# A change to a kernel

A Trainium2 kernel in raw Bass. Each change is traced through the code before it is run; then its result is given, and at the end why.

## The inputs

From the reference program:

~~~python
kernel_name = 'mk_sandwich_d1_jaxref_r8_8b87e7'
~~~

The reference program's inputs, by name, type and shape:

~~~text
L0_attn_hidden_states: float32 [2, 512, 512]
L0_attn_Wq_a: float32 [512, 192]
L0_attn_q_a_ln_w: float32 [192]
L0_attn_Wq_b: float32 [192, 6144]
L0_attn_Wkv_a: float32 [512, 128]
L0_attn_kv_a_ln_w: float32 [64]
L0_attn_Wkv_b: float32 [64, 8192]
L0_attn_Wo: float32 [4096, 512]
L0_ffn_w1q: float32 [1376, 128]
L0_ffn_a1: float32 [2, 512]
L0_ffn_b1: float32 [1376, 2]
L0_ffn_w3q: float32 [1376, 128]
L0_ffn_a3: float32 [2, 512]
L0_ffn_b3: float32 [1376, 2]
L0_ffn_w2q: float32 [512, 344]
L0_ffn_a2: float32 [2, 1376]
L0_ffn_b2: float32 [512, 2]
~~~

## The kernel

This version passes the check below. Parts that the changes do not touch are left out, as marked.

~~~python
import concourse.bass as bass
from concourse import mybir
import numpy as np
F32 = mybir.dt.float32
F32R = mybir.dt.float32r
ALU = mybir.AluOpType
ACT = mybir.ActivationFunctionType
AX = mybir.AxisListType
P = 128
BATCH, SEQ, D = 2, 512, 512
TOK = BATCH * SEQ
TB = TOK // P
QB = SEQ // P
DC = D // P
H, PAIRS = 32, 16
RQ, RKV = 192, 64
NOPE, ROPE, VD = 128, 64, 128
HR = ROPE // 2
LAT = RQ + RKV + ROPE
SCALE = float(NOPE + ROPE) ** -0.5
LN_EPS, RMS_EPS = 1e-5, 1e-6
BIG = 3.0e38
XB = 5
GATE, UP = (5, 6, 0), (7, 2, 1)
YB = (4, 5, 6)
TQ = (XB, 4)
UNITS = 2 * QB
RING = (0, 1, 2, 0, 1, 2, 0, 1, 2, 0, 1, 2, 0, 1, 2, 1)
BACK = [next(d for d in range(1, 17) if RING[k - d] == RING[k]) for k in range(16)]
PU = BATCH * UNITS
WARM = 18
EARLY = {4: ((0, 7, 0),), 5: ((1, 7, 1),), 6: ((2, 7, 2),), 7: ((3, 7, 3), (4, 6, 0)), 10: ((5, 2, 0),)}
NE = 6
HID, RANK = 1376, 2
FOLD = 4
W2C = HID // FOLD
RT = (W2C + P - 1) // P
RROWS = [min(P, W2C - P * r) for r in range(RT)]
SQ_COLS = 2 * 2 * P + 2 * RKV + 2 * 2 * ROPE
SV_COLS = 2 * RKV + 2 * D
LORA_SCALE = 0.5
CST_BYTES = 4 * (3 * SEQ + 8)
class Semaphores(dict):
    __getattr__ = dict.__getitem__
class Map:
    def __init__(self, nc, start, end):
        self.nc, self.at, self.end = nc, start, end
    def take(self, name, shape, dt=F32):
        t = self.nc.alloc_sbuf_tensor_at(name, shape, dt, offset=self.at)
        self.at += (4 * int(np.prod(shape[1:])) + 31) // 32 * 32
        assert self.at <= self.end, (name, self.at, self.end)
        return t
def build(nc, x_d, wa_d, lnw_d, cst_d, kcs_d, sq_d, sv_d, w13_d, bs_d, a13_d, a2_d, w2_d, b2_d, out_d):
    rinv_d = nc.dram_tensor("rinv_scratch", [2, QB, P], F32, kind="Internal").ap()
    wvo_d = nc.dram_tensor("wvo_scratch", [PAIRS, P, D], F32, kind="Internal").ap()
    top = nc.sbuf_usable_end // 32 * 32
    start = (nc.sbuf_base + 63) // 64 * 64
    keep = Map(nc, start, top)
    ident = keep.take("ident", [P, P])
    keep_eps = keep.take("eps", [P, 8])
    cst = keep.take("cst", [P, 3 * SEQ + 8])
    ot = keep.take("ot", [P, TB, PAIRS, P])
    late = keep.at
    mask = cst[:, 0:SEQ]
    cos1 = cst[:, SEQ:2 * SEQ]
    sin1 = cst[:, 2 * SEQ:3 * SEQ]
# ... lines 67 to 116 left out
    x1 = pro.take("x1", [P, TB, D])
# ... lines 118 to 130 left out
    bs = nc.alloc_sbuf_tensor_at("bs", [P, HID], F32, offset=start + 4 * P + 32)
    ffn = Map(nc, start + 4 * P + 32 + CST_BYTES, late)
    w13_hi = ffn.take("w13_hi", [P, 2, HID], F32R)
    w13_lo = ffn.take("w13_lo", [P, 2, HID], F32R)
    bs_s = ffn.take("bs_s", [P, HID], F32R)
    xf_hi = ffn.take("xf_hi", [P, TOK], F32R)
    xf_lo = ffn.take("xf_lo", [P, TOK], F32R)
    b2 = ffn.take("b2", [P, D])
    a2 = ffn.take("a2", [P, RT, FOLD, 32])
    b2_s = ffn.take("b2_s", [P, D], F32R)
    l2 = ffn.take("l2", [P, 2, SEQ], F32R)
    sg = ffn.take("sg", [P, 2, SEQ])
    ff2 = Map(nc, top - 4 * 2 * PAIRS * D, top)
    gu = ff2.take("gu", [P, 8, SEQ])
    fs = ff2.take("fs", [P, 2, RT, SEQ])
    fs_hi = ff2.take("fs_hi", [P, 2, RT, SEQ], F32R)
    fs_lo = ff2.take("fs_lo", [P, 2, RT, SEQ], F32R)
    ff3 = Map(nc, late, late + 28 * 1024)
    wd = ff3.take("wd", [P, RT, D])
    wd_hi = ff3.take("wd_hi", [P, RT, D], F32R)
    wd_lo = ff3.take("wd_lo", [P, RT, D], F32R)
    z2 = ff3.take("z2", [P, 2, D])
    yo = ff3.take("yo", [P, 2, D])
    st3 = ff3.take("st3", [P, 2, 16])
    bank = [nc.alloc_psum_tensor(f"bank{i}", [P, 512], F32) for i in range(8)]
    def slot(q):
        return (15, 14, 13, 12, 11, 10, 5, 4, 3, 2, 9, 8, 7, 6, 1, 0)[q]
    def absorbed(w):
        return bank[6 if isinstance(w, int) and w == 0 else XB]
    def product(t):
        return t % 2 if t else 6
    def sems(phase, words):
        return Semaphores((n, nc.alloc_semaphore(f"{phase}_{n}")) for n in words.split())
    f = sems("first", """eps_set table_set stats_made_raw ident_zero ident_made wa_in lnw_in cst_in kcs_in stats_made std_made rstd_made xn_made
        x_turned xt_hi_made xt_split wa_hi_made wa_split lat_made squares_summed std_rms_made rstd_rms_made
        q_scaled q_doubled qn_made krot_parts kvn_made kt1_made qk_turned qk_hi_made qk_split""")
    rope = lambda k: sq[:, SQ_COLS - 4 * ROPE:SQ_COLS].rearrange("p (k h n) -> p k h n", k=2, h=2)[:, k]
    sve_in = [nc.alloc_semaphore(f"sve_in{j}") for j in range(NE)]
    early_out = [nc.alloc_semaphore(f"early_out{j}") for j in range(NE)]
    x_in = [nc.alloc_semaphore(f"x_in{t}") for t in range(TB)]
    a = sems("attention", """sq_in sv_in wq_made wq_hi_made wq_split rope_hi_made rope_lo_made rope_split q_made q_rotated pe_added qt_hi_made qt_split
        s_made s_masked exp_made p_turned p_moved o_made rinv_made r_made r_moved r_out r_in o_scaled
        wvo_made wvo_moved wvo_out""")
    c = sems("projection", """xn2_made wv_in0 wv_in1 wv_in2 wv_copied wv_hi_made wv_split o_hi_made o_split o_used x1_in w13_in bs_in a13_in
        dve_step std1_made z_made std2_made fold_made dots_raw dots_made lt_zero y_turned xt2_moved lp_hi_made lp_split""")
    g = sems("forward", """wd_in b2_in a2_in w_hi_made w_split xf_hi_made xf_split bs_hi_made bs_split bs_fixed wd_hi_made wd_split
        gate_made up_made silu_made gu_made la_made fold_added fs_hi_made fs_split l2_hi_made l2_split
        b2_hi_made b2_lo_made b2_split y_made moments_raw moments_made std_made rstd_made shift_made z_made out_made
        out_sent0 out_sent1""")
    xb = x_d.rearrange("b (t p) d -> (b t) p d", p=P)
    ob = out_d.rearrange("b (t p) d -> (b t) p d", p=P)
    block = nc.Block()
    with block:
        @block.sync
        def _(sp):
            sp.dma_start(xa[:, 0, :], xb[0]).then_inc(x_in[0], 16)
            sp.dma_start(wa[:, :, :], wa_d).then_inc(f.wa_in, 16)
            for t in range(1, 4):
                sp.dma_start(xa[:, t, :], xb[t]).then_inc(x_in[t], 16)
            sp.dma_start(lnw[:, :], lnw_d).then_inc(f.lnw_in, 16)
            sp.dma_start(kcs[:, :, :, :], kcs_d).then_inc(f.kcs_in, 16)
            for t in range(4, TB):
                sp.dma_start(xa[:, t, :], xb[t]).then_inc(x_in[t], 16)
            sp.dma_start(sq[:, :], sq_d[0]).then_inc(a.sq_in, 16)
            sp.dma_start(cst[:, :], cst_d).then_inc(f.cst_in, 16)
            for j in range(NE):
                sp.dma_start(sve[:, j, :], sv_d[j]).then_inc(sve_in[j], 16)
            sp.dma_start(sv[:, :], sv_d[NE]).then_inc(a.sv_in, 16)
            def send_r(m):
                sp.wait_ge(a.r_moved, m + 1)
                sp.dma_start(rinv_d.rearrange("h i q -> (h i) q"), r8).then_inc(a.r_out, 16)
                sp.wait_ge(a.r_out, 16 * (m + 1))
                for h in range(2):
                    sp.dma_start(rsb[RKV * h:RKV * (h + 1), :].rearrange("p (o n) -> p o n", o=1),
                                 rinv_d[h:h + 1].rearrange("h i q -> h (i q)").unsqueeze(0).to_broadcast([RKV, 1, SEQ]))\
                      .then_inc(a.r_in, 16)
            def load_sq(p):
                sp.wait_ge(a.wq_split, p)
                sp.wait_ge(a.rope_split, p)
                sp.dma_start(sq[:, :], sq_d[p]).then_inc(a.sq_in, 16)
            def load_sv(p):
                sp.wait_ge(a.wvo_made, p)
                sp.dma_start(sv[:, :], sv_d[p]).then_inc(a.sv_in, 16)
            def store_wvo(p):
                sp.wait_ge(a.wvo_moved, p + 1)
                sp.dma_start(wvo_d[p], vs[:, :]).then_inc(a.wvo_out, 16)
# ... lines 217 to 233 left out
            for k in range(PAIRS // 2):
                if k == 3:
                    send_r(2 * PAIRS - 2)
                if k >= 3:
                    sp.wait_ge(c.wv_split, 2 * (k - 2))
                if k == PAIRS // 2 - 1:
                    send_r(2 * PAIRS - 1)
                    sp.wait_ge(a.wvo_out, 16 * (PAIRS - NE))
                    for out in early_out:
                        sp.wait_ge(out, 16)
                sp.dma_start(wv_raw[:, k % 3, :, :], wvo_d[2 * k:2 * k + 2].rearrange("a p n -> p a n"))\
                  .then_inc((c.wv_in0, c.wv_in1, c.wv_in2)[k % 3], 16)
            sp.wait_ge(a.o_scaled, 2 * PAIRS)
            sp.dma_start(x1[:, :, :], xb.rearrange("t p d -> p t d")).then_inc(c.x1_in, 16)
            sp.wait_ge(c.wv_split, PAIRS)
            sp.dma_start(a13[:, :, :], a13_d).then_inc(c.a13_in, 16)
            sp.dma_start(w13[:, :, :], w13_d).then_inc(c.w13_in, 16)
            sp.dma_start(bs[:, :], bs_d).then_inc(c.bs_in, 16)
            sp.wait_ge(c.o_used, 2 * TB)
            sp.dma_start(a2[:, :, :, :], a2_d).then_inc(g.a2_in, 16)
            sp.dma_start(b2[:, :], b2_d).then_inc(g.b2_in, 16)
            sp.wait_ge(c.dots_made, TB)
            sp.dma_start(wd[:, :, :], w2_d).then_inc(g.wd_in, 16)
            for t in range(TB):
                sp.wait_ge(g.out_made, t + 1)
                sp.dma_start(ob[t], yo[:, t % 2, :]).then_inc((g.out_sent0, g.out_sent1)[t % 2], 16)
            for sent in (g.out_sent0, g.out_sent1):
                sp.wait_ge(sent, 16 * (TB // 2))
        @block.gpsimd
        def _(pool):
            nc.gpsimd.memset(ident[:, :], 0.0).then_inc(f.ident_zero, 1)
            pool.wait_ge(f.ident_zero, 1)
            nc.gpsimd.affine_select(out=ident[:, :], in_=ident[:, :], compare_op=ALU.not_equal, fill=1.0,
                                    base=0, pattern=[[-1, P]], channel_multiplier=1).then_inc(f.ident_made, 1)
            for k in range(DC):
                pool.wait_ge(f.wa_hi_made, k + 1)
                nc.gpsimd.tensor_tensor(wa_lo[:, k, :], wa[:, k, :], wa_hi[:, k, :].bitcast(F32), ALU.subtract)\
                  .then_inc(f.wa_split, 1)
            def add_rotated(gi, h):
                pool.wait_ge(a.q_rotated, gi + 1)
                nc.gpsimd.tensor_tensor(qrot[RKV:P, h, :], qrot[RKV:P, h, :], qswp[RKV:P, h, :], ALU.add)\
                  .then_inc(a.pe_added, 1)
            def query_lo(gi, b, h, added):
                pool.wait_ge(a.pe_added, added)
                pool.wait_ge(a.qt_hi_made, gi + 1)
                nc.gpsimd.tensor_tensor(qt_lo[:, b, h, P:SEQ], qrot[:, h, P:SEQ], qt_hi[:, b, h, P:SEQ].bitcast(F32), ALU.subtract)\
                  .then_inc(a.qt_split, 1)
            def rope_lo(w):
                pool.wait_ge(a.rope_hi_made, w + 1)
                nc.gpsimd.tensor_tensor(w1_lo[:, :, RKV:P], rope(0), w1_hi[:, :, RKV:P].bitcast(F32), ALU.subtract)\
                  .then_inc(a.rope_lo_made, 1)
                pool.wait_ge(a.rope_lo_made, w + 1)
                nc.gpsimd.tensor_tensor(w2[64:P, :, RKV:P], rope(1)[64:P], w2[64:P, :, RKV:P].bitcast(F32), ALU.subtract)\
                  .then_inc(a.rope_split, 1)
                pool.wait_ge(a.rope_split, w + 1)
            def body(p, last=False):
                for b in (1,) if last else (1, 0):
                    for h in range(2):
                        gi = 4 * p + (2 if b else 4) + h
                        pool.wait_ge(a.qt_split, gi)
                        add_rotated(gi, h)
                        if b and h == 0 and not last:
                            pool.wait_ge(a.pe_added, gi + 1)
                            rope_lo(p + 1)
                        query_lo(gi, b, h, gi + 1)
            for t in range(3, TB + 3):
                if 0 <= t - 3 < TB:
                    u = t - 3
                    pool.wait_ge(f.krot_parts, 3 * (u + 1))
                    nc.gpsimd.tensor_tensor(kvn[:, u, RKV:P], kra[:, u, :], krb[:, u, :], ALU.add).then_inc(f.kvn_made, 1)
                    pool.wait_ge(f.q_scaled, u + 1)
                    nc.gpsimd.tensor_copy(qn[:, u, RQ:2 * P], qn[:, u, P:RQ]).then_inc(f.q_doubled, 1)
# ... lines 306 to 319 left out
            for hf in range(2):
                for r in range(RT):
                    n = RROWS[r]
                    for k in range(1, FOLD):
# ... lines 324 to 327 left out
                        nc.gpsimd.tensor_tensor(fs[0:n, hf, r, :], gu[0:n, at(0), :] if k == 1 else fs[0:n, hf, r, :],
                                                gu[0:n, at(k), :], ALU.add).then_inc(g.fold_added, 1)
        @block.scalar
        def _(act):
            def lat_view(t):
                return bank[2 + t % 2]
            def weights_hi(w, first=False):
                act.wait_ge(a.wq_made, w + 1)
                if not first:
                    act.wait_ge(a.q_made, 4 * w)
                pv = absorbed(w)[:, 0:4 * RKV].rearrange("p (k h n) -> p k h n", k=2, h=2)
                nc.scalar.activation(w1_hi[:, :, RKV:P], rope(0), ACT.Copy)
                nc.scalar.activation(w2[:, :, RKV:P], rope(1), ACT.Copy).then_inc(a.rope_hi_made, 1)
                nc.scalar.activation(w1_hi[:, :, 0:RKV], pv[:, 0], ACT.Copy)
                nc.scalar.activation(w2[:, :, 0:RKV], pv[:, 1], ACT.Copy).then_inc(a.wq_hi_made, 1)
            def query_hi(gi, b, h, s_done=None):
                act.wait_ge(a.pe_added, gi + 1)
                if s_done is not None:
                    act.wait_ge(a.s_made, s_done)
                nc.scalar.activation(qt_hi[:, b, h, P:SEQ], qrot[:, h, P:SEQ], ACT.Copy).then_inc(a.qt_hi_made, 1)
            def exponent(U, k, s_first=False, old=None):
                n = P * (k % QB + 1)
                act.wait_ge(a.s_masked, U + 1)
                if not s_first:
                    act.wait_ge(a.p_turned, U - 3)
                if old is not None:
                    act.wait_ge(a.rinv_made, old)
                nc.scalar.activation(pr[:, k % 4, 0:n], ss[:, RING[k], 0:n], ACT.Exp, bias=negmax[:, k % 8:k % 8 + 1],
                                     scale=-1.0, accum_out=rsum[:, k:k + 1]).then_inc(a.exp_made, 1)
            def move_p(U, k, old=None):
                i, h, b = k % QB, k // QB % 2, k // UNITS
                act.wait_ge(a.p_turned, U + 1)
                if old is not None:
                    act.wait_ge(a.o_made, old)
                nc.scalar.activation(pt[:, b, h, 0:i + 1, i * P:(i + 1) * P],
                                     bank[2 + k % 2][:, 0:(i + 1) * P].rearrange("p (j q) -> p j q", q=P),
                                     ACT.Copy).then_inc(a.p_moved, 1)
            def move_r(m, turned=None, first=False):
                act.wait_ge(a.r_made, m + 1)
                if turned is not None:
                    act.wait_ge(a.p_turned, turned)
                if not first:
                    act.wait_ge(a.o_scaled, m)
                nc.scalar.activation(r8, bank[2][0:2 * QB, 3 * P:], ACT.Copy).then_inc(a.r_moved, 1)
            def split_weights(q):
                act.wait_ge((c.wv_in0, c.wv_in1, c.wv_in2)[q // 2 % 3], 16 * (q // 6 + 1))
                nc.scalar.activation(wv[:, slot(q), 0, :], wv_raw[:, q // 2 % 3, q % 2, :], ACT.Copy)\
                  .then_inc(c.wv_hi_made, 1)
            def split_output(t, hh):
                if t:
                    act.wait_ge(c.o_used, 2 * t + hh - 1)
                if hh:
                    act.wait_ge(a.o_scaled, 2 * PAIRS - (1 if t < QB else 0))
                nc.scalar.activation(o_s[:, hh, 0, :, :], ot[:, t, 8 * hh:8 * hh + 8, :], ACT.Copy)\
                  .then_inc(c.o_hi_made, 1)
            def lora_hi(u):
                act.wait_ge(c.y_turned, u + 1)
                nc.scalar.activation(lx[:, u * P:(u + 1) * P], bank[4][:, 0:P], ACT.Copy,
                                     scale=cst[:, 3 * SEQ:3 * SEQ + 1]).then_inc(c.lp_hi_made, 1)
            def second_deviation(u):
                act.wait_ge(c.dve_step, 9 * u + 7)
                nc.scalar.activation(st2[:, 8:9], st2[:, 7:8], ACT.Sqrt, bias=eps_ln).then_inc(c.std2_made, 1)
            def normalise_sum(u):
                act.wait_ge(c.dve_step, 9 * u + 9)
                if u:
                    act.wait_ge(c.dots_made, u)
                nc.scalar.activation(xn2[:, :], x1[:, u, :], ACT.Identity, scale=st2[:, 11:12],
                                     bias=st2[:, 12:13]).then_inc(c.xn2_made, 1)
            def move_turned(u):
                act.wait_ge(c.y_turned, u + 1)
                nc.scalar.activation(xft[:, u * P:(u + 1) * P], bank[4][:, P:2 * P], ACT.Copy).then_inc(c.xt2_moved, 1)
            def body(p, first=False, last=False):
                for k in range(PU):
                    if last and k == 6:
# ... lines 402 to 433 left out
            def deviation(t):
                act.wait_ge(f.stats_made, t + 1)
                nc.scalar.activation(st1[:, t, 8:9], st1[:, t, 7:8], ACT.Sqrt, bias=eps_ln).then_inc(f.std_made, 1)
            def move_early(t):
                for j, b, _ in EARLY[t]:
                    act.wait_ge(a.wvo_made, j + 1)
                    nc.scalar.activation(early[j], bank[b][:, :], ACT.Copy).then_inc(a.wvo_moved, 1)
            def turned_hi(u):
                act.wait_ge(f.x_turned, u + 1)
                if u >= 4:
                    act.wait_ge(f.lat_made, u - 3)
                nc.scalar.activation(xt_hi[:, u % 4, :, :], bank[u % 2][:, :].rearrange("p (c n) -> p c n", c=DC),
                                     ACT.Copy).then_inc(f.xt_hi_made, 1)
# ... lines 447 to 507 left out
            for t in range(TB + 1):
                if 0 < t < TB:
                    split_output(t, 1)
                if 0 <= t - 1 < TB:
                    u = t - 1
                    act.wait_ge(c.dve_step, 9 * u + 2)
                    nc.scalar.activation(st2[:, 8:9], st2[:, 7:8], ACT.Sqrt, bias=eps_ln).then_inc(c.std1_made, 1)
                    act.wait_ge(c.dve_step, 9 * u + 4)
                    nc.scalar.activation(zb[:, :], bank[product(u)][:, :], ACT.Identity, scale=st2[:, 9:10],
                                         bias=st2[:, 10:11]).then_inc(c.z_made, 1)
                if 0 <= t - 1 < TB:
                    second_deviation(t - 1)
# ... lines 520 to 531 left out
                if t == 5:
                    act.wait_ge(c.o_split, 10)
                    act.wait_ge(c.bs_in, 16)
                    nc.scalar.activation(bs_s[:, :], bs[:, :], ACT.Copy, scale=cst[:, 3 * SEQ + 5:3 * SEQ + 6]).then_inc(g.bs_hi_made, 1)
                    act.wait_ge(c.xt2_moved, QB)
                    nc.scalar.activation(xf_hi[:, 0:SEQ], xft[:, 0:SEQ], ACT.Copy).then_inc(g.xf_hi_made, 1)
            def down_hi(hf, r):
                n = RROWS[r]
                act.wait_ge(g.fold_added, 3 * (3 * hf + r + 1))
                nc.scalar.activation(fs_hi[0:n, hf, r, :], fs[0:n, hf, r, :], ACT.Copy).then_inc(g.fs_hi_made, 1)
            def lora_down_hi(hf):
                act.wait_ge(g.la_made, RT * (hf + 1))
                nc.scalar.activation(l2[:, hf, :], bank[3][:, :], ACT.Copy, scale=LORA_SCALE).then_inc(g.l2_hi_made, 1)
            for hf in range(2):
                for n in range(12):
                    G, rows = 12 * hf + n, RROWS[n // FOLD]
                    act.wait_ge(g.gate_made, G + 1)
                    if G >= 2:
# ... lines 550 to 557 left out
                    if G == 8:
                        move_turned(TB - 1)
                        lora_hi(TB - 1)
                        act.wait_ge(c.xt2_moved, TB)
                        nc.scalar.activation(xf_hi[:, SEQ:TOK], xft[:, SEQ:TOK], ACT.Copy).then_inc(g.xf_hi_made, 1)
                    if G == 12:
                        act.wait_ge(g.wd_in, 16)
                        nc.scalar.activation(wd_hi[:, :, :], wd[:, :, :], ACT.Copy).then_inc(g.wd_hi_made, 1)
                    if n in (7, 11):
                        down_hi(hf, n // FOLD - 1)
                    if G == 13:
                        down_hi(0, RT - 1)
                    if G == 14:
                        lora_down_hi(0)
                    if G == 16:
                        act.wait_ge(g.b2_in, 16)
                        nc.scalar.activation(b2_s[:, :], b2[:, :], ACT.Copy).then_inc(g.b2_hi_made, 1)
            down_hi(1, RT - 1)
            lora_down_hi(1)
            for t in range(TB):
                act.wait_ge(g.moments_made, t + 1)
                nc.scalar.activation(st3[:, t % 2, 8:9], st3[:, t % 2, 7:8], ACT.Sqrt, bias=eps_ln)\
                  .then_inc(g.std_made, 1)
                act.wait_ge(g.shift_made, t + 1)
                nc.scalar.activation(z2[:, t % 2, :], bank[YB[t % 3]][:, :], ACT.Identity, scale=st3[:, t % 2, 9:10],
                                     bias=st3[:, t % 2, 10:11]).then_inc(g.z_made, 1)
        @block.vector
        def _(dve):
            def weights_lo(w):
                dve.wait_ge(a.wq_hi_made, w + 1)
                pv = absorbed(w)[:, 0:4 * RKV].rearrange("p (k h n) -> p k h n", k=2, h=2)
                nc.vector.tensor_tensor(w1_lo[:, :, 0:RKV], pv[:, 0], w1_hi[:, :, 0:RKV].bitcast(F32), ALU.subtract)
                nc.vector.tensor_tensor(w2[64:P, :, 0:RKV], pv[64:P, 1], w2[64:P, :, 0:RKV].bitcast(F32), ALU.subtract)\
                  .then_inc(a.wq_split, 1)
            def rotate_swapped(gi, h, first=False):
                dve.wait_ge(a.q_made, gi + 1)
                if not first:
                    dve.wait_ge(a.pe_added, gi - 1)
                G = bank[6 + h]
                nc.vector.tensor_tensor(qswp[64:96, h, :], G[96:128, :], sin1[96:128, :], ALU.mult)
                nc.vector.tensor_tensor(qswp[96:128, h, :], G[64:96, :], sin1[64:96, :], ALU.mult)
            def rotate_own(gi, h, first=False):
                if not first:
                    dve.wait_ge(a.qt_split, gi - 1)
                    dve.wait_ge(a.s_made, QB * (gi - 2) + 1)
                nc.vector.tensor_tensor(qrot[:, h, :], bank[6 + h][:, :], cos1, ALU.mult).then_inc(a.q_rotated, 1)
            def mask_and_max(U, k, first=False):
                n = P * (k % QB + 1)
                dve.wait_ge(a.s_made, U + 1)
                if BACK[k] == 2 and not first:
                    dve.wait_ge(a.exp_made, U - 1)
                nc.vector.tensor_tensor_reduce(out=ss[:, RING[k], 0:n], in0=bank[k % 2][:, 0:n], in1=mask[:, SEQ - n:SEQ],
                                               scale=-SCALE, scalar=3.4e38, op0=ALU.add, op1=ALU.min,
                                               accum_out=negmax[:, k % 8:k % 8 + 1]).then_inc(a.s_masked, 1)
            def invert(m, b, first=False):
                dve.wait_ge(a.exp_made, UNITS * (m + 1))
                if not first:
                    dve.wait_ge(a.r_made, m)
                nc.vector.reciprocal(rinv, rsum[:, UNITS * b:UNITS * (b + 1)]).then_inc(a.rinv_made, 1)
            def scale_o(m, p, b):
                dve.wait_ge(a.r_in, 32 * (m + 1))
                dve.wait_ge(a.o_made, m + 1)
                nc.vector.tensor_tensor(ot[:, b * QB:(b + 1) * QB, p, :],
                                        bank[4][:, :].rearrange("p (t n) -> p t n", t=QB),
                                        rsb[:, :].rearrange("p (t n) -> p t n", t=QB), ALU.mult).then_inc(a.o_scaled, 1)
            def split_weights(q):
                raw = wv_raw[:, q // 2 % 3, q % 2, :]
                if q < 6:
                    dve.wait_ge((c.wv_in0, c.wv_in1, c.wv_in2)[q // 2], 16)
                    nc.vector.tensor_copy(wv[:, slot(q), 0, :], raw).then_inc(c.wv_copied, 1)
                    dve.wait_ge(c.wv_copied, q + 1)
                else:
                    dve.wait_ge(c.wv_hi_made, q - 5)
                nc.vector.tensor_tensor(wv[:, slot(q), 1, :], raw, wv[:, slot(q), 0, :].bitcast(F32), ALU.subtract)\
                  .then_inc(c.wv_split, 1)
            def split_output(t, hh):
                dve.wait_ge(c.o_hi_made, 2 * t + hh + 1)
                nc.vector.tensor_tensor(o_s[:, hh, 1, :, :], ot[:, t, 8 * hh:8 * hh + 8, :],
                                        o_s[:, hh, 0, :, :].bitcast(F32), ALU.subtract).then_inc(c.o_split, 1)
            def lora_lo(u):
                dve.wait_ge(c.lp_hi_made, u + 1)
                nc.vector.scalar_tensor_tensor(lx[:, u * P:(u + 1) * P], bank[4][:, 0:P], cst[:, 3 * SEQ + 1:3 * SEQ + 2],
                                               lx[:, u * P:(u + 1) * P].bitcast(F32), ALU.mult, ALU.add)\
                  .then_inc(c.lp_split, 1)
            def body(p, first=False, last=False):
                for k in range(PU):
                    n = k + 2
# ... lines 645 to 677 left out
            def moments(t):
                dve.wait_ge(x_in[t], 16)
                nc.vector.bn_stats(st1[:, t, 0:6], xa[:, t, :]).then_inc(f.stats_made_raw, 1)
                dve.wait_ge(f.stats_made_raw, t + 1)
                nc.vector.bn_aggr(st1[:, t, 6:8], st1[:, t, 0:6]).then_inc(f.stats_made, 1)
            def normalise(t):
                dve.wait_ge(f.std_made, t + 1)
                nc.vector.reciprocal(st1[:, t, 9:10], st1[:, t, 8:9]).then_inc(f.rstd_made, 1)
                dve.wait_ge(f.rstd_made, t + 1)
                nc.vector.tensor_scalar(xn[:, t, :], xa[:, t, :], st1[:, t, 6:7], st1[:, t, 9:10],
                                        ALU.subtract, ALU.mult).then_inc(f.xn_made, 1)
            def turned_lo(u):
                dve.wait_ge(f.xt_hi_made, u + 1)
                nc.vector.tensor_tensor(xt_lo[:, u % 4, :, :], bank[u % 2][:, :].rearrange("p (c n) -> p c n", c=DC),
                                        xt_hi[:, u % 4, :, :].bitcast(F32), ALU.subtract).then_inc(f.xt_split, 1)
            moments(0)
            for t in range(TB + 4):
                if 1 <= t - 2 < TB:
                    turned_lo(t - 2)
                if 0 <= t - 3 < TB:
# ... lines 698 to 702 left out
                    dve.wait_ge(f.std_rms_made, u + 1)
                    nc.vector.reciprocal(st1[:, u, 14:16], st1[:, u, 12:14]).then_inc(f.rstd_rms_made, 1)
                    nc.vector.tensor_tensor(kra[:, u, :], lat[:, RQ + RKV:LAT], kcs[:, q, 0, :], ALU.mult)\
                      .then_inc(f.krot_parts, 1)
                    nc.vector.tensor_tensor(krb[:, u, 0:HR], lat[:, LAT - HR:LAT], kcs[:, q, 1, 0:HR], ALU.mult)\
                      .then_inc(f.krot_parts, 1)
                    nc.vector.tensor_tensor(krb[:, u, HR:ROPE], lat[:, RQ + RKV:LAT - HR], kcs[:, q, 1, HR:ROPE],
                                            ALU.mult).then_inc(f.krot_parts, 1)
                    dve.wait_ge(f.rstd_rms_made, u + 1)
                    rq, rc = st1[:, u, 14:15], st1[:, u, 15:16]
                    nc.vector.scalar_tensor_tensor(qn[:, u, 0:RQ], lat[:, 0:RQ], rq, lnw[:, 0:RQ], ALU.mult, ALU.mult)\
                      .then_inc(f.q_scaled, 1)
                    nc.vector.scalar_tensor_tensor(kvn[:, u, 0:RKV], lat[:, RQ:RQ + RKV], rc, lnw[:, RQ:RQ + RKV],
                                                   ALU.mult, ALU.mult).then_inc(f.qn_made, 1)
                if t < TB:
                    normalise(t)
# ... lines 719 to 751 left out
            def step(ins, sem):
                steps[0] += 1
                ins.then_inc(sem, 1)
                dve.wait_ge(sem, steps[0])
            def statistics(st, src, sem):
                step(nc.vector.bn_stats(st[:, 0:6], src), sem)
                step(nc.vector.bn_aggr(st[:, 6:8], st[:, 0:6]), sem)
            def second_scale(u):
                dve.wait_ge(c.std2_made, u + 1)
                step(nc.vector.reciprocal(st2[:, 11:12], st2[:, 8:9]), c.dve_step)
                step(nc.vector.tensor_scalar(st2[:, 12:13], st2[:, 6:7], st2[:, 11:12], -1.0, ALU.mult, ALU.mult),
                     c.dve_step)
            def fold_sum(u):
                dve.wait_ge(c.xn2_made, u + 1)
                if u >= 2:
                    dve.wait_ge(c.y_turned, u - 1)
                nc.vector.tensor_reduce(fold[:, u % 2, :], xn2[:, :].rearrange("p (c n) -> p n c", c=DC), AX.X, ALU.add)\
                  .then_inc(c.fold_made, 1)
# ... lines 770 to 786 left out
            def split_gate(n):
                r, k = n // FOLD, n % FOLD
                cols = slice(k * W2C + r * P, k * W2C + r * P + RROWS[r])
                dve.wait_ge(g.w_hi_made, 2)
                nc.vector.tensor_tensor(w13_lo[:, :, cols], w13[:, :, cols], w13_hi[:, :, cols].bitcast(F32),
                                        ALU.subtract).then_inc(g.w_split, 1)
# ... lines 793 to 798 left out
            for t in range(TB + 1):
# ... lines 800 to 804 left out
                if 0 <= t - 1 < TB:
# ... lines 806 to 810 left out
                    if u:
                        lora_dots(u - 1, (2, 3) if t < TB else (2,))
                    dve.wait_ge(c.z_made, u + 1)
                    if u == 0:
                        dve.wait_ge(c.x1_in, 16)
# ... lines 816 to 833 left out
                if t == 6:
                    dve.wait_ge(g.bs_hi_made, 1)
                    nc.vector.scalar_tensor_tensor(bs_s[:, :], bs[:, :], cst[:, 3 * SEQ + 6:3 * SEQ + 7], bs_s[:, :].bitcast(F32),
                                                   ALU.mult, ALU.add).then_inc(g.bs_split, 1)
                    dve.wait_ge(g.xf_hi_made, 1)
                    nc.vector.tensor_tensor(xf_lo[:, 0:SEQ], xft[:, 0:SEQ], xf_hi[:, 0:SEQ].bitcast(F32), ALU.subtract)\
                      .then_inc(g.xf_split, 1)
            def down_lo(hf, r):
                n = RROWS[r]
                dve.wait_ge(g.fs_hi_made, 3 * hf + r + 1)
                nc.vector.tensor_tensor(fs_lo[0:n, hf, r, :], fs[0:n, hf, r, :], fs_hi[0:n, hf, r, :].bitcast(F32),
                                        ALU.subtract).then_inc(g.fs_split, 1)
            def lora_down_lo(hf):
                dve.wait_ge(g.l2_hi_made, hf + 1)
                nc.vector.scalar_tensor_tensor(l2[:, hf, :], bank[3][:, :], cst[:, 3 * SEQ + 2:3 * SEQ + 3],
                                               l2[:, hf, :].bitcast(F32), ALU.mult, ALU.subtract).then_inc(g.l2_split, 1)
            for hf in range(2):
                for n in range(12):
# ... lines 852 to 857 left out
                    nc.vector.tensor_tensor(gu[0:rows, G % 8, :], bank[UP[G % 3]][0:rows, :], sg[0:rows, G % 2, :],
                                            ALU.mult).then_inc(g.gu_made, 1)
                    if G + 7 < 12:
                        split_gate(G + 7)
# ... lines 862 to 871 left out
                                                ALU.subtract).then_inc(g.xf_split, 1)
                    if G == 14:
                        dve.wait_ge(g.wd_hi_made, 1)
                        nc.vector.tensor_tensor(wd_lo[:, :, :], wd[:, :, :], wd_hi[:, :, :].bitcast(F32), ALU.subtract)\
                          .then_inc(g.wd_split, 1)
                    if G == 18:
                        dve.wait_ge(g.b2_hi_made, 1)
                        nc.vector.scalar_tensor_tensor(b2[:, :], b2[:, :], cst[:, 3 * SEQ + 3:3 * SEQ + 4],
                                                       b2_s[:, :].bitcast(F32), ALU.mult, ALU.subtract)\
                          .then_inc(g.b2_lo_made, 1)
                        dve.wait_ge(g.b2_lo_made, 1)
                        nc.vector.tensor_scalar(b2_s[:, :], b2[:, :], cst[:, 3 * SEQ + 4:3 * SEQ + 5], None, ALU.mult)\
                          .then_inc(g.b2_split, 1)
                    if n == 8:
                        down_lo(hf, 0)
                    if G == 13:
                        down_lo(0, 1)
                    if G == 14:
                        down_lo(0, 2)
                    if G == 15:
                        lora_down_lo(0)
            down_lo(1, 1)
            down_lo(1, 2)
            lora_down_lo(1)
            for t in range(TB + 1):
                if t < TB:
                    st = st3[:, t % 2, :]
                    dve.wait_ge(g.y_made, t + 1)
                    nc.vector.bn_stats(st[:, 0:6], bank[YB[t % 3]][:, :]).then_inc(g.moments_raw, 1)
                    dve.wait_ge(g.moments_raw, t + 1)
                    nc.vector.bn_aggr(st[:, 6:8], st[:, 0:6]).then_inc(g.moments_made, 1)
                if t:
                    u = t - 1
                    dve.wait_ge(g.z_made, u + 1)
                    if u >= 2:
                        dve.wait_ge((g.out_sent0, g.out_sent1)[u % 2], 16 * (u // 2))
                    nc.vector.tensor_tensor(yo[:, u % 2, :], x1[:, u, :], z2[:, u % 2, :], ALU.add).then_inc(g.out_made, 1)
                if t < TB:
                    dve.wait_ge(g.std_made, t + 1)
                    nc.vector.reciprocal(st[:, 9:10], st[:, 8:9]).then_inc(g.rstd_made, 1)
                    dve.wait_ge(g.rstd_made, t + 1)
                    nc.vector.tensor_scalar(st[:, 10:11], st[:, 6:7], st[:, 9:10], -1.0, ALU.mult, ALU.mult)\
                      .then_inc(g.shift_made, 1)
        @block.tensor
        def _(pe):
            def three(out, w_hi, w_lo, x_hi, x_lo, start, stop):
                nc.tensor.matmul(out, w_hi, x_hi, start=start, stop=False)
                nc.tensor.matmul(out, w_hi, x_lo, start=False, stop=False)
                return nc.tensor.matmul(out, w_lo, x_hi, start=False, stop=stop)
            def absorb_query(w):
                pe.wait_ge(a.sq_in, 16 * (w + 1))
                for k in range(2):
                    for h in range(2):
                        last = nc.tensor.matmul(absorbed(w)[:, (2 * k + h) * RKV:(2 * k + h + 1) * RKV],
                                                sq[:, (2 * h + k) * P:(2 * h + k + 1) * P],
                                                sq[:, 4 * P + h * RKV:4 * P + (h + 1) * RKV], start=True, stop=True)
                last.then_inc(a.wq_made, 1)
            def query(gi, b, h, w=None, first=False):
                if w is not None:
                    pe.wait_ge(a.wq_split, w + 1)
                    pe.wait_ge(a.rope_split, w + 1)
                if not first:
                    pe.wait_ge(a.q_rotated, gi - 1)
                out, tok = bank[6 + h][:, :], slice(b * SEQ, (b + 1) * SEQ)
                three(out, w1_hi[:, h, :], w1_lo[:, h, :], ql_hi[:, 0, tok], ql_lo[:, 0, tok], True, False)
                nc.tensor.matmul(out, w2[:, h, :], ql_hi[:, 1, tok], start=False, stop=False)
                nc.tensor.matmul(out, w2[:, h, :], ql_lo[:, 1, tok], start=False, stop=True).then_inc(a.q_made, 1)
            def scores(U, k, gi, first=False):
                i, h, b = k % QB, k // QB % 2, k // UNITS
                if i == 0:
# ... lines 942 to 948 left out
                if i == 0:
                    nc.tensor.matmul(bank[k % 2][:, 0:P], qrot[:, h, 0:P], kt1[:, b, :], start=True, stop=True)\
                      .then_inc(a.s_made, 1)
                    return
                keys = slice(b * SEQ, b * SEQ + (i + 1) * P)
                three(bank[k % 2][:, 0:(i + 1) * P], qt_hi[:, b, h, i * P:(i + 1) * P], qt_lo[:, b, h, i * P:(i + 1) * P],
                      kt_hi[:, keys], kt_lo[:, keys], True, True).then_inc(a.s_made, 1)
            def turn_p(U, k, first=False, r=None):
                pe.wait_ge(a.exp_made, U + 1)
                if not first:
                    pe.wait_ge(a.p_moved, U - 1)
                if r is not None:
                    turn_r(r)
                for j in range(k % QB + 1):
                    last = nc.tensor.transpose(bank[2 + k % 2][:, j * P:(j + 1) * P], pr[:, k % 4, j * P:(j + 1) * P],
                                               ident[:, :])
                last.then_inc(a.p_turned, 1)
            def output(m, b, js, first=False):
                if 0 in js:
                    pe.wait_ge(a.p_moved, UNITS * (m + 1))
                    if not first:
                        pe.wait_ge(a.o_scaled, m)
                for j in js:
                    for h in range(2):
                        last = nc.tensor.matmul(bank[4][RKV * h:RKV * (h + 1), j * P:SEQ], kvn[:, QB * b + j, 0:RKV],
                                                pt[:, b, h, j, j * P:SEQ], start=(j == 0), stop=(j == QB - 1),
                                                skip_group_check=True)
                if QB - 1 in js:
                    last.then_inc(a.o_made, 1)
            def turn_r(m):
                pe.wait_ge(a.rinv_made, m + 1)
                nc.tensor.transpose(bank[2][0:2 * QB, 3 * P:], rinv, ident[:, :]).then_inc(a.r_made, 1)
            def absorb_output(j, b=XB, w=sv):
                pe.wait_ge(a.sv_in if j >= NE else sve_in[j], 16 * (j - NE + 1) if j >= NE else 16)
                for h in range(2):
                    last = nc.tensor.matmul(bank[b][RKV * h:RKV * (h + 1), :], w[:, h * RKV:(h + 1) * RKV],
                                            w[:, 2 * RKV + h * D:2 * RKV + (h + 1) * D], start=True, stop=True)
                last.then_inc(a.wvo_made, 1)
            def absorb_early(t):
                for j, b, moved in EARLY[t]:
                    if moved:
                        pe.wait_ge(a.wvo_moved, moved)
                    if b == 6:
                        pe.wait_ge(a.wq_split, 1)
                    if b == 2:
                        pe.wait_ge(f.qn_made, TB - 1)
                    absorb_output(j, b, sve[:, j, :])
            def project(t, hh, ks=range(PAIRS // 2)):
                pe.wait_ge(c.o_split, 2 * t + hh + 1)
                if t >= 2 and hh == 0:
                    pe.wait_ge(c.z_made, t - 1)
                for k in ks:
                    q = 8 * hh + k
                    if t == 0:
                        pe.wait_ge(c.wv_split, q + 1)
                    last = three(bank[product(t)][:, :], o_s[:, hh, 0, k, :], o_s[:, hh, 1, k, :],
                                 wv[:, slot(q), 0, :], wv[:, slot(q), 1, :], q == 0, q == PAIRS - 1)
                if PAIRS // 2 - 1 in ks:
                    last.then_inc(c.o_used, 1)
            def body(p, first=False, last=False):
                for k in range(PU):
                    n = k + 2
# ... lines 1011 to 1041 left out
            def latents(u):
                pe.wait_ge(f.xt_split, u + 1)
                if u >= 2:
                    pe.wait_ge(f.qn_made, u - 1)
                for k in range(DC):
                    if u == 0:
                        pe.wait_ge(f.wa_split, k + 1)
                    last = three(bank[2 + u % 2][:, 0:LAT], xt_hi[:, u % 4, k, :], xt_lo[:, u % 4, k, :],
                                 wa_hi[:, k, :], wa_lo[:, k, :], k == 0, k == DC - 1)
                last.then_inc(f.lat_made, 1)
# ... lines 1052 to 1054 left out
            for t in range(TB + 4):
# ... lines 1056 to 1064 left out
                if 0 <= t - 4 < TB:
# ... lines 1066 to 1073 left out
                    nc.tensor.transpose(tq[:, P:2 * P], qn[:, u, P:2 * P], ident[:, :])
                    nc.tensor.transpose(tq[:, 2 * P:3 * P], kvn[:, u, :], ident[:, :]).then_inc(f.qk_turned, 1)
                if t == TB:
                    pe.wait_ge(f.qk_split, QB)
# ... lines 1078 to 1095 left out
            def turn_y(u):
                pe.wait_ge(c.fold_made, u + 1)
                pe.wait_ge(c.dots_made, u + 1)
                if u:
                    pe.wait_ge(c.xt2_moved, u)
                    pe.wait_ge(c.lp_split, u)
                nc.tensor.transpose(bank[4][:, P:2 * P], fold[:, u % 2, :], ident[:, :])
                nc.tensor.transpose(bank[4][:, 0:P], lt[:, u % 2, :, :].rearrange("p g n -> p (g n)"), ident[:, :]).then_inc(c.y_turned, 1)
            turn_r(2 * PAIRS - 1)
            pe.wait_ge(a.s_masked, PU * PAIRS)
# ... lines 1106 to 1113 left out
            def hidden(which, G):
                n, tok = G % 12, slice(G // 12 * SEQ, (G // 12 + 1) * SEQ)
                j = n % FOLD * W2C + n // FOLD * P
                return bank[(GATE, UP)[which][G % 3]][0:RROWS[n // FOLD], :], slice(j, j + RROWS[n // FOLD]), tok
            def gate_or_up(which, G):
                out, cols, tok = hidden(which, G)
                three(out, w13_hi[:, which, cols], w13_lo[:, which, cols], xf_hi[:, tok], xf_lo[:, tok], True, False)
            def low_rank(G):
                for j in range(4):
                    out, cols, tok = hidden(j % 2, G + j // 2)
                    nc.tensor.matmul(out, bs_s[32 * j:32 * j + 32, cols], lx[32 * j:32 * j + 32, tok], start=False, stop=True,
                                     tile_position=(32 * j, 0)).then_inc((g.gate_made, g.up_made)[j % 2], 1)
            def lora_down(hf, r):
                G, rows = 12 * hf + 4 * r, RROWS[r]
                pe.wait_ge(g.a2_in, 16)
                pe.wait_ge(g.gu_made, G + 4)
                if hf and r == 0:
                    pe.wait_ge(g.l2_split, 1)
                for k in range(FOLD):
                    last = nc.tensor.matmul(bank[3][32 * k:32 * k + 32, :], a2[0:rows, r, k, :], gu[0:rows, (G + k) % 8, :],
                                            start=(r == 0), stop=(r == RT - 1), tile_position=(0, 32 * k),
                                            skip_group_check=True)
                last.then_inc(g.la_made, 1)
# ... lines 1137 to 1139 left out
            for hf in range(2):
                for n in range(12):
                    G = 12 * hf + n
# ... lines 1143 to 1147 left out
                    if G == 2:
                        pe.wait_ge(c.z_made, TB)
                    if G >= 3:
                        pe.wait_ge(g.silu_made, G - 2)
                    gate_or_up(0, G)
                    if G >= 3:
                        pe.wait_ge(g.gu_made, G - 2)
                    gate_or_up(1, G)
                    if G % 2:
                        low_rank(G - 1)
                    if G == 3:
                        turn_y(TB - 2)
                    if G == 7:
                        turn_y(TB - 1)
                    if n in (5 if hf else 7, 9):
                        lora_down(hf, n // 8)
                    if G == 13:
                        lora_down(0, RT - 1)
            pe.wait_ge(g.wd_split, 1)
            pe.wait_ge(g.b2_split, 1)
            for t in range(TB):
                if t == 1:
                    lora_down(1, RT - 1)
                hf, q = t // QB, t % QB * P
                pe.wait_ge(g.fs_split, 3 * (hf + 1))
                pe.wait_ge(g.l2_split, hf + 1)
                if t in (1, 2):
                    pe.wait_ge(g.silu_made, 21 + t)
                if t >= 3:
                    pe.wait_ge(g.z_made, t - 2)
                for r in range(RT):
                    n = RROWS[r]
                    three(bank[YB[t % 3]][:, :], fs_hi[0:n, hf, r, q:q + P], fs_lo[0:n, hf, r, q:q + P], wd_hi[0:n, r, :],
                          wd_lo[0:n, r, :], r == 0, False)
                nc.tensor.matmul(bank[YB[t % 3]][:, :], l2[:, hf, q:q + P], b2_s[:, :], start=False, stop=True)\
                  .then_inc(g.y_made, 1)
def kernel(**inputs):
    import concourse.bacc as bacc
    from concourse.bass_utils import run_bass_kernel_spmd
    I = {k.removeprefix("L0_"): np.asarray(v) for k, v in inputs.items()}
    x = I["attn_hidden_states"]
    f32 = np.float32
    evens_odds = np.r_[0:ROPE:2, 1:ROPE:2]
    def put(shape, *parts):
        a = np.zeros(shape, f32)
        for at, v in parts:
            a[at] = v
        return a
    wkv_a = np.concatenate([I["attn_Wkv_a"][:, :RKV], I["attn_Wkv_a"][:, RKV:][:, evens_odds]], 1)
    wa = np.concatenate([I["attn_Wq_a"], wkv_a], 1).reshape(DC, P, LAT).transpose(1, 0, 2)
    lnw = np.broadcast_to(np.concatenate([I["attn_q_a_ln_w"], I["attn_kv_a_ln_w"]]), (P, RQ + RKV))
    inv = (1.0 / f32(10000.0) ** (np.arange(0, ROPE, 2, dtype=f32) / f32(ROPE))).astype(f32)
    ang = np.outer(np.arange(SEQ, dtype=f32), inv).astype(f32)
    cos, sin = np.cos(ang).astype(f32), np.sin(ang).astype(f32)
    cst = np.zeros((P, 3 * SEQ + 8), f32)
    cst[:, SEQ - P:SEQ] = np.where(np.arange(P)[None, :] > np.arange(P)[:, None], f32(-BIG), f32(0))
    cst[:64, SEQ:2 * SEQ] = 1
    cst[64:, SEQ:2 * SEQ] = np.concatenate([cos.T, cos.T])
    cst[64:96, 2 * SEQ:3 * SEQ] = sin.T
    cst[96:128, 2 * SEQ:3 * SEQ] = -sin.T
# ... lines 1208 to 1242 left out
    args = [nc.dram_tensor(k, v.shape, F32, kind="ExternalInput").ap() for k, v in arrays.items()]
    out = nc.dram_tensor("out", x.shape, F32, kind="ExternalOutput").ap()
# ... lines 1245 to 1248 left out
~~~

## The check

Each version is built for the chip and then run in the instruction-level simulator with its race detector on. The run must end, and the outputs must be finite and agree with the reference within bounds. A version can fail by a data race, a semaphore race, a deadlock, NaN or inf, wrong values, a read of memory that it has not written, or a refusal by the build. The simulator fills memory that was never written with NaN and refuses most reads of bytes that still belong to an earlier tile.

## Change 1, to the kernel above

~~~diff
--- before.py
+++ after.py
@@ -39,6 +39,7 @@
 SQ_COLS = 2 * 2 * P + 2 * RKV + 2 * 2 * ROPE
 SV_COLS = 2 * RKV + 2 * D
 LORA_SCALE = 0.5
+HALVES = (slice(0, D // 2), slice(D // 2, D))
 CST_BYTES = 4 * (3 * SEQ + 8)
 class Semaphores(dict):
     __getattr__ = dict.__getitem__
@@ -152,11 +153,14 @@
     z2 = ff3.take("z2", [P, 2, D])
     yo = ff3.take("yo", [P, 2, D])
     st3 = ff3.take("st3", [P, 2, 16])
+    st4 = ff3.take("st4", [P, 2, 6])
     bank = [nc.alloc_psum_tensor(f"bank{i}", [P, 512], F32) for i in range(8)]
     def slot(q):
         return (15, 14, 13, 12, 11, 10, 5, 4, 3, 2, 9, 8, 7, 6, 1, 0)[q]
     def absorbed(w):
         return bank[6 if isinstance(w, int) and w == 0 else XB]
+    def y_bank(t, j=0):
+        return bank[UP[0] if j else YB[t % 3]]
     def product(t):
         return t % 2 if t else 6
     def sems(phase, words):
@@ -176,7 +180,7 @@
     g = sems("forward", """wd_in b2_in a2_in w_hi_made w_split xf_hi_made xf_split bs_hi_made bs_split bs_fixed wd_hi_made wd_split
         gate_made up_made silu_made gu_made la_made fold_added fs_hi_made fs_split l2_hi_made l2_split
         b2_hi_made b2_lo_made b2_split y_made moments_raw moments_made std_made rstd_made shift_made z_made out_made
-        out_sent0 out_sent1""")
+        out_sent0 out_sent1 out_sent2""")
     xb = x_d.rearrange("b (t p) d -> (b t) p d", p=P)
     ob = out_d.rearrange("b (t p) d -> (b t) p d", p=P)
     block = nc.Block()
@@ -255,10 +259,13 @@
             sp.wait_ge(c.dots_made, TB)
             sp.dma_start(wd[:, :, :], w2_d).then_inc(g.wd_in, 16)
             for t in range(TB):
-                sp.wait_ge(g.out_made, t + 1)
-                sp.dma_start(ob[t], yo[:, t % 2, :]).then_inc((g.out_sent0, g.out_sent1)[t % 2], 16)
+                for j, cols in enumerate(HALVES if t == TB - 1 else (slice(0, D),)):
+                    sp.wait_ge(g.out_made, t + 1 + j)
+                    sp.dma_start(ob[t][:, cols], yo[:, t % 2, cols]).then_inc(
+                        g.out_sent2 if j else (g.out_sent0, g.out_sent1)[t % 2], 16)
             for sent in (g.out_sent0, g.out_sent1):
                 sp.wait_ge(sent, 16 * (TB // 2))
+            sp.wait_ge(g.out_sent2, 16)
         @block.gpsimd
         def _(pool):
             nc.gpsimd.memset(ident[:, :], 0.0).then_inc(f.ident_zero, 1)
@@ -579,8 +586,9 @@
                 nc.scalar.activation(st3[:, t % 2, 8:9], st3[:, t % 2, 7:8], ACT.Sqrt, bias=eps_ln)\
                   .then_inc(g.std_made, 1)
                 act.wait_ge(g.shift_made, t + 1)
-                nc.scalar.activation(z2[:, t % 2, :], bank[YB[t % 3]][:, :], ACT.Identity, scale=st3[:, t % 2, 9:10],
-                                     bias=st3[:, t % 2, 10:11]).then_inc(g.z_made, 1)
+                for j, cols in enumerate(HALVES if t == TB - 1 else (slice(0, D),)):
+                    nc.scalar.activation(z2[:, t % 2, cols], y_bank(t, j)[:, cols], ACT.Identity,
+                                         scale=st3[:, t % 2, 9:10], bias=st3[:, t % 2, 10:11]).then_inc(g.z_made, 1)
         @block.vector
         def _(dve):
             def weights_lo(w):
@@ -893,25 +901,36 @@
             down_lo(1, 1)
             down_lo(1, 2)
             lora_down_lo(1)
-            for t in range(TB + 1):
-                if t < TB:
-                    st = st3[:, t % 2, :]
+            def add_sum(u, j=0):
+                cols = HALVES[j] if u == TB - 1 else slice(0, D)
+                dve.wait_ge(g.z_made, u + 1 + j)
+                if u >= 2 and j == 0:
+                    dve.wait_ge((g.out_sent0, g.out_sent1)[u % 2], 16 * (u // 2))
+                nc.vector.tensor_tensor(yo[:, u % 2, cols], x1[:, u, cols], z2[:, u % 2, cols], ALU.add)\
+                  .then_inc(g.out_made, 1)
+            for t in range(TB):
+                st = st3[:, t % 2, :]
+                if t < TB - 1:
                     dve.wait_ge(g.y_made, t + 1)
                     nc.vector.bn_stats(st[:, 0:6], bank[YB[t % 3]][:, :]).then_inc(g.moments_raw, 1)
                     dve.wait_ge(g.moments_raw, t + 1)
                     nc.vector.bn_aggr(st[:, 6:8], st[:, 0:6]).then_inc(g.moments_made, 1)
-                if t:
-                    u = t - 1
-                    dve.wait_ge(g.z_made, u + 1)
-                    if u >= 2:
-                        dve.wait_ge((g.out_sent0, g.out_sent1)[u % 2], 16 * (u // 2))
-                    nc.vector.tensor_tensor(yo[:, u % 2, :], x1[:, u, :], z2[:, u % 2, :], ALU.add).then_inc(g.out_made, 1)
-                if t < TB:
-                    dve.wait_ge(g.std_made, t + 1)
-                    nc.vector.reciprocal(st[:, 9:10], st[:, 8:9]).then_inc(g.rstd_made, 1)
-                    dve.wait_ge(g.rstd_made, t + 1)
-                    nc.vector.tensor_scalar(st[:, 10:11], st[:, 6:7], st[:, 9:10], -1.0, ALU.mult, ALU.mult)\
-                      .then_inc(g.shift_made, 1)
+                else:
+                    add_sum(t - 1)
+                    for j in range(2):
+                        dve.wait_ge(g.y_made, t + 1 + j)
+                        nc.vector.bn_stats(st4[:, j, :], y_bank(t, j)[:, HALVES[j]]).then_inc(g.moments_raw, 1)
+                    dve.wait_ge(g.moments_raw, t + 2)
+                    nc.vector.bn_aggr(st[:, 6:8], st4[:, :, :]).then_inc(g.moments_made, 1)
+                if 0 < t < TB - 1:
+                    add_sum(t - 1)
+                dve.wait_ge(g.std_made, t + 1)
+                nc.vector.reciprocal(st[:, 9:10], st[:, 8:9]).then_inc(g.rstd_made, 1)
+                dve.wait_ge(g.rstd_made, t + 1)
+                nc.vector.tensor_scalar(st[:, 10:11], st[:, 6:7], st[:, 9:10], -1.0, ALU.mult, ALU.mult)\
+                  .then_inc(g.shift_made, 1)
+            for j in range(2):
+                add_sum(TB - 1, j)
         @block.tensor
         def _(pe):
             def three(out, w_hi, w_lo, x_hi, x_lo, start, stop):
@@ -1175,12 +1194,13 @@
                     pe.wait_ge(g.silu_made, 21 + t)
                 if t >= 3:
                     pe.wait_ge(g.z_made, t - 2)
-                for r in range(RT):
-                    n = RROWS[r]
-                    three(bank[YB[t % 3]][:, :], fs_hi[0:n, hf, r, q:q + P], fs_lo[0:n, hf, r, q:q + P], wd_hi[0:n, r, :],
-                          wd_lo[0:n, r, :], r == 0, False)
-                nc.tensor.matmul(bank[YB[t % 3]][:, :], l2[:, hf, q:q + P], b2_s[:, :], start=False, stop=True)\
-                  .then_inc(g.y_made, 1)
+                for j, cols in enumerate(HALVES if t == TB - 1 else (slice(0, D),)):
+                    for r in range(RT):
+                        n = RROWS[r]
+                        three(y_bank(t, j)[:, cols], fs_hi[0:n, hf, r, q:q + P], fs_lo[0:n, hf, r, q:q + P],
+                              wd_hi[0:n, r, cols], wd_lo[0:n, r, cols], r == 0, False)
+                    nc.tensor.matmul(y_bank(t, j)[:, cols], l2[:, hf, q:q + P], b2_s[:, cols], start=False, stop=True)\
+                      .then_inc(g.y_made, 1)
 def kernel(**inputs):
     import concourse.bacc as bacc
     from concourse.bass_utils import run_bass_kernel_spmd
~~~

### Trace

1. The diff, in order.
- `HALVES` is two column slices, 0:256 and 256:512.
- `st4 = ff3.take("st4", [P, 2, 6])` is a new SBUF tensor.
- `y_bank(t, j)` gives `bank[YB[t % 3]]` for j=0 and `bank[UP[0]]`, bank 7, for j=1.
- `out_sent2` is a new semaphore.
- SP sends the last tile (t=7) as two column halves, waiting on `out_made` at `t + 1 + j`.
- ACT writes `z2` for t=7 in two halves and increments `z_made` twice.
- DVE: `add_sum` replaces the inline add, t=7 takes two `bn_stats` into `st4` and one `bn_aggr`, and `add_sum(6)` now precedes the t=7 moments.
- PE: t=7 runs two accumulation groups of 256 columns, in banks 5 and 7, with two `y_made` increments.

2. Space of `st4`. HID=1376 gives W2C=344 and RT=3. `wd`, `wd_hi` and `wd_lo` take 3*6144 = 18432 bytes, `z2` 4096, `yo` 4096 and `st3` 128, which makes 26752. `st4` rounds 48 up to 64, so 26816. The map ends at 28672, so the assert holds with 1856 bytes left. Other maps that start at `late` are partly left out, but the added 64 bytes lie inside the range `ff3` had already declared. At t=7 the data read by these printed stages are `x1`, `fs_hi`, `fs_lo`, `wd_hi`, `wd_lo`, `l2`, `b2_s`, `z2`, `yo` and `st3`. The position of `x1` is not printed, and no printed line places it there.

3. Is every byte of `st4` written before its read? The two `bn_stats` write `st4[:, 0, :]` and `st4[:, 1, :]`, six words each, as the passing code writes six words at `st[:, 0:6]`. `bn_aggr` reads both groups as one contiguous run of twelve words. `moments_raw` stands at 7 after t=6, the two increments make 8 and 9, and the wait is `t + 2` = 9. This is a same-engine read after write, which the Trainium skill's VectorE page says needs a semaphore; this wait supplies it. Each half has 256 elements, so the groups carry equal weight and the aggregate is the full-row mean and variance.

4. Does bank 7 still have another user when PE starts half 1 of t=7? Its last forward use is `UP[G % 3]` with G%3=0, that is G=21. The reader is the DVE product into `gu`, which makes `gu_made` 22. PE at t=1 calls `lora_down(1, RT - 1)`, which waits `g.gu_made` at `G + 4` with G = 12+8 = 20, so 24. That is past 22 and is earlier on the same queue than t=7. The writes of `low_rank(20)` to that bank are PE's own, and the product read them. Bank 7 is idle by then.

5. Is bank 5 free for half 0? YB[7 % 3] is YB[1] = 5, last used at t=4. PE waits `z_made` at t-2 = 5, and the fifth increment is ACT's read of t=4. DVE's `bn_stats` of t=4 came before that, through `moments_made` and `shift_made`. `z_made` gains its extra increment only at t=7, so earlier thresholds keep their meaning.

6. The accumulation groups. Half 0 writes bank 5 columns 0:256, and half 1 writes bank 7 columns 256:512. Each has start at r=0, then eight more split products, then the `l2` matmul with stop. The PSUM page of the Trainium skill says first_mm clears bits over the whole 2 KiB bank. Had both halves shared one bank, PE's second group would also have met DVE's read of the first in the same bank. Distinct banks rule out both problems. Readers take `y_bank(t, j)[:, cols]`, so no unwritten half is read. The operands `wd_hi[0:n, r, cols]` and `b2_s[:, cols]` have 256 columns matching the output, starting at partition 0.

7. `y_made`: t=0..6 give 1..7 and t=7 gives 8 then 9. DVE waits `t + 1 + j` = 8 and 9. Its first `bn_stats` can run while PE fills bank 7, but reads bank 5. ACT's reads of both banks follow `shift_made` 8, which follows `bn_aggr` and `y_made` 9.

8. Could moving `add_sum(6)` ahead deadlock? It waits `z_made` 7. ACT's t=6 copy needs `shift_made` 7, which DVE issued at the end of its t=6 trip. It also waits `out_sent0` at 48, and tiles 0, 2 and 4 supply 48 after `out_made` 5. PE's t=7 products need only `z_made` 5. Nothing in the chain points back to a later DVE instruction.

9. The DVE loop by hand. At t=0 moments run with no add. t=1 to t=6 run moments, then `add_sum(t-1)`, so tiles 0 to 5. t=7 runs `add_sum(6)`, then moments, reciprocal and shift. After the loop come `add_sum(7, 0)` and `add_sum(7, 1)`. Every tile is added once, giving `out_made` 1..7, 8 and 9. SP waits 8 and 9 for its halves.

10. Reuse of the parity-1 slots at t=7. `st3[:, 1, ...]` was last read for t=5. ACT's copy with its scale and bias made `z_made` 6, which DVE waited in `add_sum(5)` at t=6. That copy also followed the t=5 shift. `z2[:, 1]` was last read by `add_sum(5)`, which incremented `out_made` to 6. `add_sum(6)` and the t=7 statistics follow on strict FIFO VectorE, and ACT's write waits `shift_made` 8. The rewrite is behind the read.

11. `yo[:, 1, ...]`: `add_sum(7, 0)` waits `out_sent1` at 16*(7//2) = 48, the DMAs of t=1, 3 and 5. Half 1 skips the wait, but its queue has already passed it. At t=7, half 0 adds 16 to `out_sent1`, making 64, which the final wait 16*(TB//2) expects. Half 1 adds 16 to `out_sent2`, waited at 16. Each wait counts one complete set, and no other DMA shares `out_sent2`. The two DRAM column ranges are disjoint.

12. Semaphore count: one name is added. The printed lists come to roughly 150, below the 256 on the core, of which some are reserved. The lines partly left out (body, kernel, lora_dots, scores) do not touch the altered names in anything printed.

13. Weighing: no step leaves an open fault. The riskiest new access is PE's write to bank 7 at t=7, closed by `pe.wait_ge(g.gu_made, G + 4)` at 24 within `lora_down(1, RT - 1)`. Next is the three-dimensional `st4` input to `bn_aggr`, with its read ordered by `moments_raw` 9; acceptance of that shape by the builder is the remaining uncertainty. The forecast is that the version passes.

Verdict before the run: it passes the check (chance of passing: 90 in 100).

### Result

The version passed the check. It also gave the right result on a Trainium2 chip.

## Why change 1 passed

A near version failed with a data race:

~~~text
PsumBankConflict: PSUM bank conflict (core 0): DVE READ(bank5) and the earlier PE WRITE(bank5) both use PSUM bank 5, partitions 0-31, and nothing orders them: the earlier instruction is PE instruction #2860 and engine DVE is only synchronized with PE instructions through #2850.
Prior Instruction I-9551 :  PE Matmult out=[dt.float32@bank5_set+256:[[512, 128], [1, 256]]] in=[dt.float32r@b2_s_112_set+256:[[512, 128], [1, 256]], dt.float32r@l2_113_set+896:[[1024, 128], [1, 128]]] start_tensor_calc=False stop_tensor_calc=True tile_size=(128, 128) tile_position=(0, 0)  update:S[forward_y_made]++1
[cut]
~~~

From that version to this one (the hunks that bear on the fault; one other is left out):

~~~diff
--- before.py
+++ after.py
@@ -160,4 +160,6 @@
     def absorbed(w):
         return bank[6 if isinstance(w, int) and w == 0 else XB]
+    def y_bank(t, j=0):
+        return bank[UP[0] if j else YB[t % 3]]
     def product(t):
         return t % 2 if t else 6
@@ -918,5 +920,5 @@
                     for j in range(2):
                         dve.wait_ge(g.y_made, t + 1 + j)
-                        nc.vector.bn_stats(st4[:, j, :], bank[YB[t % 3]][:, HALVES[j]]).then_inc(g.moments_raw, 1)
+                        nc.vector.bn_stats(st4[:, j, :], y_bank(t, j)[:, HALVES[j]]).then_inc(g.moments_raw, 1)
                     dve.wait_ge(g.moments_raw, t + 2)
                     nc.vector.bn_aggr(st[:, 6:8], st4[:, :, :]).then_inc(g.moments_made, 1)
@@ -1193,10 +1195,10 @@
                 if t >= 3:
                     pe.wait_ge(g.z_made, t - 2)
-                for cols in HALVES if t == TB - 1 else (slice(0, D),):
+                for j, cols in enumerate(HALVES if t == TB - 1 else (slice(0, D),)):
                     for r in range(RT):
                         n = RROWS[r]
-                        three(bank[YB[t % 3]][:, cols], fs_hi[0:n, hf, r, q:q + P], fs_lo[0:n, hf, r, q:q + P],
+                        three(y_bank(t, j)[:, cols], fs_hi[0:n, hf, r, q:q + P], fs_lo[0:n, hf, r, q:q + P],
                               wd_hi[0:n, r, cols], wd_lo[0:n, r, cols], r == 0, False)
-                    nc.tensor.matmul(bank[YB[t % 3]][:, cols], l2[:, hf, q:q + P], b2_s[:, cols], start=False, stop=True)\
+                    nc.tensor.matmul(y_bank(t, j)[:, cols], l2[:, hf, q:q + P], b2_s[:, cols], start=False, stop=True)\
                       .then_inc(g.y_made, 1)
 def kernel(**inputs):
~~~

The riskiest place is the last tile (t=7), where DVE reads the first column half while PE fills the second. The rule, from the PSUM skill page and from the message, is that two engines must not touch one bank and quadrant unordered, even at disjoint columns. The keeping line is `return bank[UP[0] if j else YB[t % 3]]`: half 0 goes to bank 5, half 1 to bank 7.

In the near version both the PE products and `bn_stats(st4[:, j, :], bank[YB[t % 3]][:, HALVES[j]])` used bank 5. The message's PE matmul writes `bank5_set+256` from `b2_s_112_set+256`, so it closes the second half. DVE was synchronized through #2850, and the conflicting write is #2860. Ten instructions separate them, which is one half's nine split products plus the `l2` matmul. So the wait `dve.wait_ge(g.y_made, t + 1 + j)` at 8 covered only the first half. The DVE reader is likely the first `bn_stats`; the message does not name it.

Bank 7 is free by then. Its last `gu` product, G=21, makes `gu_made` 22, and PE waited for 24 in `lora_down(1, RT - 1)` at t=1. Bank 5 is free through `pe.wait_ge(g.z_made, t - 2)` at 5.

The trace in hindsight. The forecast was right. Step 6 decided it: it named the PE write against the DVE read in a shared bank, which the near version's run shows; step 4 closed bank 7.

Step 8 is false in "need only `z_made` 5": those products also wait `fs_split` 6 and `l2_split` 2. Both were already met on PE's queue at t=4, so no cycle follows.

Step 6 overstates with "both problems": in a shared bank, half 0's group has stopped before half 1's start, and that start clears bits, not data. Only the PE write against the DVE read is a fault.

Step 12's "roughly 150" is a loose estimate: the printed names and lists make 141 with `out_sent2`, still below the 256 on the core, of which some are reserved.

The pass settles the doubt about the three-dimensional `st4` input to `bn_aggr`, and step 2's unprinted place of `x1`. Step 2's list of the data read at t=7 leaves out `eps_ln`, the bias of ACT's `Sqrt`, whose place is not printed either; the pass covers it too.

To carry over. When a tile's accumulation is split so that another engine reads the first part while PE writes the second, check that the parts lie in different PSUM banks, since disjoint columns of one bank still conflict, and check that the added bank's last reader was waited for.
